# A change to a kernel

A Trainium2 kernel in raw Bass. Each change is traced through the code before it is run; then its result is given, and at the end why.

## The inputs

From the reference program:

~~~python
kernel_name = 'mk_gnn_ffn_d1_gnn_r32_4f9da9'
~~~

The reference program's inputs, by name, type and shape:

~~~text
x: float32 [3125, 256]
src: int32 [53125]
dst: int32 [53125]
L0_gnn_W_self: float32 [256, 256]
L0_gnn_W_neigh: float32 [256, 256]
L0_gnn_b: float32 [256]
L0_ffn_gate_w: float32 [256, 16]
L0_ffn_gate_b: float32 [16]
L0_ffn_w1: float32 [16, 256, 512]
L0_ffn_b1: float32 [16, 512]
L0_ffn_w2: float32 [16, 512, 256]
L0_ffn_b2: float32 [16, 256]
L0_ffn_gamma: float32 [256]
L0_ffn_beta: float32 [256]
~~~

## The kernel

This version passes the check below. Parts that the changes do not touch are left out, as marked.

~~~python
import concourse.bass as bass
from concourse import mybir
from contextlib import ExitStack
N = 3125
D = 256
E = 53125
NEXP = 16
F = 512
EPS = 1e-5
P = 128
KC = D // P
FC = F // P
BT = 125
NB = N // BT
GB = 5
NG = NB // GB
GT = GB * BT
ET = -(-E // P)
TPR = 8
ER = ET // TPR
# ... lines 21 to 24 left out
NIT = ET // RING
LAG = 2
AGGW = N + P + 9
FAR = 1.0e6
NWIN = -(-N // P)
# ... lines 30 to 38 stand in the diff
NTHR = -(-N // P)
def build(nc, x, src, dst, w_self, w_neigh, gnn_b, gate_w, gate_b, w1, b1, w2, b2, gamma, beta, out):
    f32, f16, i32, u32 = mybir.dt.float32, mybir.dt.float16, mybir.dt.int32, mybir.dt.uint32
    ALU = mybir.AluOpType
    ACT = mybir.ActivationFunctionType
    AX = mybir.AxisListType
    ctx = ExitStack()
    with ctx:
        def sb(name, shape, dt=f32):
            return ctx.enter_context(nc.sbuf_tensor(name, shape, dt))
        def sem(name):
            return ctx.enter_context(nc.semaphore(name))
        def dram(name, shape, dt=f32):
            return nc.dram_tensor(name, shape, dt, kind="Internal").ap()
# ... lines 53 to 59 stand in the diff
        AGG = sb("AGG", [P, KC + 1, AGGW])
        ident = sb("ident", [P, P])
        ident16 = sb("ident16", [P, P], f16)
        iota = sb("iota", [P, P])
        iotap = sb("iotap", [P, 1])
        iota16 = sb("iota16", [P, P], f16)
        ones16 = sb("ones16", [P, P], f16)
        bias_one = sb("bias_one", [1, BT])
# ... lines 68 to 71 left out
        gw = sb("gw", [P, KC, NEXP])
        brow = sb("brow", [1, D])
        gb_b = sb("gb_b", [BT, NEXP])
        beta_b = sb("beta_b", [BT, D])
        b1T = sb("b1T", [P, NEXP * FC])
        need = sb("need", [1, ER + 1])
        lg = sb("lg", [BT, NEXP])
        m8 = sb("m8", [BT, 8])
# ... lines 80 to 88 stand in the diff
            a = at[0]
            at[0] += words
            assert at[0] <= ARENA, at[0]
            return arena[:, a:a + words]
        pro = W2[:, :, :, :, :].rearrange("p e s c f -> p (e s c f)").bitcast(f32)
        X = pro[0:BT, 0:NB * D].rearrange("p (b d) -> p b d", d=D)
# ... lines 95 to 130 left out
        hx_x = part(D)
        hT = part(2 * KC * BT // 2).bitcast(f16).rearrange("p (a k t) -> p a k t", a=2, k=KC)
        deg = part(BT)
        meanT = part(KC * BT).rearrange("p (k t) -> p k t", t=BT)
        xx = part(2 * D).rearrange("p (a d) -> p a d", d=D)
        xh = part(D).bitcast(f16).rearrange("p (a d) -> p a d", d=D)
        xtT = part(KC * BT).rearrange("p (k t) -> p k t", t=BT)
        stats = part(6)[0:BT, :]
# ... lines 139 to 147 stand in the diff
        AFTER_GT = N + 1
        ag = [AFTER_GT]
        def spare(words):
            a = ag[0]
            ag[0] += words
            assert ag[0] <= (KC + 1) * AGGW, ag[0]
            return agg_f[:, a:a + words]
        wt = spare(NB * 2)[0:BT, :].rearrange("p (b k) -> p b k", k=2)
        dl = spare(NB)[0:BT, :]
        e1 = spare(NB)[0:BT, :]
        oh2 = spare(NB * 2 * NEXP)[0:BT, :].rearrange("p (b k e) -> p b k e", k=2, e=NEXP)
# ... lines 159 to 175 stand in the diff
        hr = part(2 * F).rearrange("p (s t) -> p s t", t=F)
        hh = part(2 * F // 2).bitcast(f16).rearrange("p (s t) -> p s t", t=F)
        hl = part(2 * F // 2).bitcast(f16).rearrange("p (s t) -> p s t", t=F)
        yo = part(4 * D).rearrange("p (s d) -> p s d", d=D)
        WPLACE = 2 * KC * F + 4 * FC * D
        agg_w = agg_f[:, AFTER_GT:AFTER_GT + WPLACE].bitcast(f16)
# ... lines 182 to 188 stand in the diff
        w2_f = W2[:, :, :, :, :].rearrange("p e s c f -> p (e s c f)").bitcast(f32)
        late = [f[:, s * GB * 2 * D:(s + 1) * GB * 2 * D] for f in (w1_f, w2_f) for s in range(6)]
        XX3 += late[0:NG - 1]
        XX3 = [z.rearrange("p (b a d) -> p b a d", a=2, d=D) for z in XX3]
        late = late[NG - 1:]
        Z = [z.rearrange("p (b k d) -> p b k d", k=2, d=D) for z in late[0:NG]]
        late = late[NG:]
        Y = [late[c // 2][:, c % 2 * GB * D:(c % 2 + 1) * GB * D].rearrange("p (b d) -> p b d", d=D) for c in range(NG)]
# ... lines 197 to 202 left out
        rstd3 = [part(GB)[0:BT, :] for _ in range(2)]
        nmr3 = [part(GB)[0:BT, :] for _ in range(2)]
        tmp3 = [part(GB)[0:BT, :] for _ in range(2)]
        PS = ctx.enter_context(nc.psum_tensor("PS", [P, 8, 512], f32))
        p_agg = [PS[:, b * (KC + 1):(b + 1) * (KC + 1), 0:P] for b in range(2)]
        p_hT = PS[:, 6, 0:KC * P].bitcast(f16).rearrange("p (a k t) -> p a k t", a=2, k=KC)
        p_xT = PS[:, 6, KC * P:2 * KC * P].rearrange("p (k t) -> p k t", t=P)
        p_x1 = PS[0:BT, 7, 0:D]
        p_lg = PS[0:BT, 7, D:D + NEXP]
# ... lines 212 to 218 stand in the diff
        p_sum = [PS[0:BT, 3 * s:3 * s + 3, :].rearrange("p n (h d) -> p (n h) d", d=D) for s in range(2)]
        const_loaded = sem("const_loaded")
        consts_made = sem("consts_made")
        edges_loaded = sem("edges_loaded")
        edge_pads = sem("edge_pads")
        x_loaded = [sem(f"x_loaded{c}") for c in range(NG)]
# ... lines 225 to 236 left out
        dve_step = sem("dve_step")
# ... lines 238 to 245 left out
        adds_done = sem("adds_done")
# ... lines 247 to 250 left out
        w2_hi = sem("w2_hi")
        w2_lo = sem("w2_lo")
# ... lines 253 to 265 left out
        xx_stored = sem("xx_stored")
        xh_stored = sem("xh_stored")
        xtT_made = sem("xtT_made")
        xtT_copied = sem("xtT_copied")
        logits = sem("logits")
        logits_out = sem("logits_out")
# ... lines 272 to 283 stand in the diff
        ohs_made = sem("ohs_made")
        pos_made = sem("pos_made")
        counted = sem("counted")
# ... lines 287 to 293 stand in the diff
        meta_taken = sem("meta_taken")
        w1_copied = sem("w1_copied")
        w2_copied = sem("w2_copied")
        l1_done = sem("l1_done")
# ... lines 298 to 303 left out
        zx_loaded = [sem(f"zx_loaded{q}") for q in range(NG)]
# ... lines 305 to 317 left out
        DMA = 16
        def carry(engine):
            engine.sem_inc(waits_passed, 1)
        def counted_link(engine, signal, base):
            n = [0]
            def link(ins, alone=False):
                n[0] += 1
                ins.then_inc(signal, 1)
                engine.wait_ge(signal, base + n[0])
                if alone:
                    carry(engine)
# ... lines 329 to 337 left out
        def run_item(job, n, ahead, m):
            k = n + ahead
            if m is not None:
                job(k % 4, m + k // 4)
            elif 0 <= k < NITEM:
                job(k % 4, k // 4)
        block = ctx.enter_context(nc.Block())
        SPANS = [(0, LAG, "both", None), (LAG, LAG + 1, "both", "first"), (LAG + 1, NEXP - 1, "both", "block"),
# ... lines 346 to 353 stand in the diff
            rest = E - full * L
            sp.wait_ge(edge_pads, 3)
            for t, a in ((srow, src), (drow, dst), (drow2, dst)):
                sp.dma_start(t[0:full, :], a[0:full * L].rearrange("(r c) -> r c", c=L)).then_inc(edges_loaded, DMA)
                sp.dma_start(t[full:ER, 0:rest], a[full * L:E].rearrange("(r c) -> r c", r=1)).then_inc(edges_loaded, DMA)
            for c in range(NG):
                sp.dma_start(X[:, c * GB:(c + 1) * GB, :], x_b[c]).then_inc(x_loaded[c], DMA)
# ... lines 361 to 368 left out
            for c in range(NG):
# ... lines 370 to 373 left out
                sp.dma_start(h_b[c], H16[:, c * GB:(c + 1) * GB, :, :].rearrange("p b a d -> p b (a d)")).then_inc(h_stored, DMA)
            sp.wait_ge(h_stored, NG * DMA)
            sp.wait_ge(edge_out, 6)
            sp.sem_inc(w1_lo, 1)
            sp.sem_inc(w2_lo, 1)
            sp.sem_inc(hT_made, 1)
            sp.sem_inc(x1_made, 1)
            sp.sem_inc(xx_stored, DMA)
            sp.sem_inc(xh_stored, DMA)
            def block_load(j):
                sp.wait_ge(hT_made, j + 1)
                sp.dma_start(hx_h[0:BT, :, :], h_tab[bass.ds(j * BT, BT), :].rearrange("p (a d) -> p a d", a=2)).then_inc(hxh_loaded, DMA)
                sp.wait_ge(x1_made, j + 1)
                sp.dma_start(hx_x[0:BT, :], x[bass.ds(j * BT, BT), :]).then_inc(hxx_loaded, DMA)
            def block_store(j):
                sp.wait_ge(x1_ready, j + 1)
                sp.dma_start(xx_tab[bass.ds(j * BT, BT), :].rearrange("p (a d) -> p a d", a=2), xx[0:BT, :, :]).then_inc(xx_stored, DMA)
                sp.wait_ge(xt_lo, j + 1)
                carry(sp)
                sp.dma_start(xh_tab[bass.ds(j * BT, BT), :].rearrange("p (a d) -> p a d", a=2), xh[0:BT, :, :]).then_inc(xh_stored, DMA)
            for lo, hi, weights, own in SPANS:
                with sp.Fori(lo, hi) as i:
                    if weights == "both":
                        sp.wait_ge(w1_lo, i + 1)
                        sp.dma_start(wstg1.rearrange("p (k f) -> p k f", f=F),
                                     w1[bass.ds(i, 1), :, :].rearrange("e (k p) f -> p (e k) f", p=P)).then_inc(w1_loaded, DMA)
                        sp.wait_ge(w2_lo, i + 1)
                        sp.dma_start(wstg2.rearrange("p (c d) -> p c d", d=D),
                                     w2[bass.ds(i, 1), :, :].rearrange("e (c p) d -> p (e c) d", p=P)).then_inc(w2_loaded, DMA)
                    if weights == "last w1":
                        sp.wait_ge(w2_lo, NEXP)
                        sp.dma_start(wstg2.rearrange("p (k f) -> p k f", f=F),
                                     w1[NEXP - 1, :, :].rearrange("(k p) f -> p k f", p=P)).then_inc(w1_loaded, DMA)
                    if own:
                        block_load(i - LAG)
                    if own in ("block", "last"):
# ... lines 410 to 443 stand in the diff
            sp.wait_ge(w2_copied, NITEM)
            xx_load(1)
            for s in range(4):
                sp.wait_ge(yo_out[s], NITEM // 4 * DMA)
            for q in range(NG):
                if q >= 2:
                    xx_load(q)
                sp.dma_start(Z[q][0:BT, :, :, :],
                             z_tab[2 * q * GT:2 * (q + 1) * GT, :].rearrange("(b p k) d -> p b k d", p=BT, k=2)).then_inc(zx_loaded[q], DMA)
# ... lines 453 to 455 left out
            sp.wait_ge(out_stored, NG * DMA)
        @block.gpsimd
        def _(pool):
            g = nc.gpsimd
            g.iota(iota[:, :], [[1, P]], base=0, channel_multiplier=0, allow_small_or_imprecise_dtypes=True).then_inc(consts_made, 1)
            g.iota(iotap[:, :], [[0, 1]], base=0, channel_multiplier=1, allow_small_or_imprecise_dtypes=True).then_inc(consts_made, 1)
            g.iota(need[0:1, 1:ER + 1], [[BT, NIT], [0, 2]], base=-BT * (LAG - 1), channel_multiplier=0,
                   allow_small_or_imprecise_dtypes=True).then_inc(consts_made, 1)
            g.memset(ident[:, :], 0.0).then_inc(consts_made, 1)
            g.memset(lower[:, :], 0.0).then_inc(consts_made, 1)
            g.memset(bias_one[:, :], WSS).then_inc(consts_made, 1)
            g.memset(ones16[:, :], 1.0).then_inc(consts_made, 1)
# ... lines 468 to 470 left out
            g.affine_select(out=ident[:, :], in_=ident[:, :], compare_op=ALU.not_equal, fill=1.0,
                            base=0, pattern=[[-1, P]], channel_multiplier=1).then_inc(consts_made, 1)
            g.affine_select(out=lower[:, :], in_=lower[:, :], compare_op=ALU.is_ge, fill=1.0,
                            base=0, pattern=[[-1, BT]], channel_multiplier=1).then_inc(consts_made, 1)
            g.tensor_copy(iota16[:, :], iota[:, :]).then_inc(consts_made, 1)
            pool.wait_ge(consts_made, 11)
            g.tensor_copy(ident16[:, :], ident[:, :]).then_inc(consts_made, 1)
# ... lines 478 to 481 left out
            for c in range(POOL_LOW):
                bs = slice(c * GB, (c + 1) * GB)
                pool.wait_ge(h_hi, c + 1)
                g.tensor_tensor(H16[:, bs, 1, :], H[:, bs, :], H16[:, bs, 0, :], ALU.subtract).then_inc(h_lo, 1)
            pool.wait_ge(h_stored, NG * DMA)
            pool.wait_ge(flag_ready, 1)
            flag = pool.value_load(irregular[0:1, 0:1], min_val=0, max_val=1)
            with pool.If(flag == 1):
                with pool.Fori(0, NWIN) as w:
                    with pool.Fori(0, ER) as r:
                        pool.wait_ge(fb_staged, ER * w + r + 1)
                        carry(pool)
                        for j in range(TPR):
                            g.indirect_dma_start(msg[:, j // QT, j % QT, :, :].rearrange("p a d -> p (a d)"), None, h_tab[:, :],
                                                 bass.IndirectOffsetOnAxis(ap=stage[:, j // QT, j % QT:j % QT + 1], axis=0)
                                                 ).then_inc(fb_gathered[j], DMA)
            with pool.Fori(0, NIT) as i:
                for s in range(QR):
                    pool.wait_ge(stage_ready, QR * i + s + 1)
                    carry(pool)
                    for u in range(QT):
                        g.indirect_dma_start(msg[:, s, u, :, :].rearrange("p a d -> p (a d)"), None, h_tab[:, :],
# ... lines 504 to 536 stand in the diff
                    pool_step(s, m)
            for n in range(NITEM - 4, NITEM):
                pool_step(n)
            def add_x1(q):
                pool.wait_ge(scaled, q + 1)
                g.tensor_tensor(Y[q][0:BT, :, :], Y[q][0:BT, :, :], XX3[q][0:BT, :, 0, :], ALU.add).then_inc(out_ready, 1)
            def add_z(q):
                pool.wait_ge(zx_loaded[q], 2 * DMA)
                for bs in BANKED:
                    g.tensor_tensor(Z[q][0:BT, bs, 0, :], Z[q][0:BT, bs, 0, :], Z[q][0:BT, bs, 1, :], ALU.add).then_inc(z_added, 1)
# ... lines 547 to 553 left out
        def _(act):
            a = nc.scalar
            act.wait_ge(edge_T, 1)
            a.activation(srcT[:, 0:ET].rearrange("p (r j) -> p j r", j=TPR), PS[:, 0:TPR, 0:ER], ACT.Copy).then_inc(edge_out, 1)
            a.activation(relT[:, 0:ET].rearrange("p (r j) -> p j r", j=TPR), PS[:, 0:TPR, P:P + ER], ACT.Copy).then_inc(edge_out, 1)
            a.activation(base_row[0:1, :], PS[0:1, 0, 2 * P:2 * P + ER], ACT.Copy).then_inc(edge_out, 1)
            a.activation(b1T[:, :], PS[:, 2, 2 * P:2 * P + NEXP * FC], ACT.Copy).then_inc(edge_out, 1)
# ... lines 561 to 565 left out
            act.wait_ge(h_stored, NG * DMA)
# ... lines 567 to 575 left out
            def stage_quad(i, s):
                act.wait_ge(quads_done, QR * i + s + 1)
                a.activation(stage[:, s, :], srcT[:, bass.ds(RING * i + QT * s, QT)], ACT.Copy).then_inc(stage_ready, 1)
# ... lines 579 to 581 left out
            def xt_high(j):
                act.wait_ge(xt_made, j + 1)
                act.wait_ge(xh_stored, DMA * (j + 1))
# ... lines 585 to 588 left out
            for lo, hi, weights, first, second in LATE:
                with act.Fori(lo, hi) as i:
# ... lines 591 to 598 left out
                    if weights == "both":
                        act.wait_ge(w1_loaded, DMA * i)
                        a.activation(W1[:, bass.ds(i - 1, 1), 0, :, :].rearrange("p e k f -> p (e k f)"), wstg1, ACT.Copy, scale=WS1).then_inc(w1_hi, 1)
# ... lines 602 to 607 left out
                    if weights == "both":
                        act.wait_ge(w2_loaded, DMA * i)
                        a.activation(W2[:, bass.ds(i - 1, 1), 0, :, :].rearrange("p e c d -> p (e c d)"), wstg2, ACT.Copy, scale=WS2).then_inc(w2_hi, 1)
# ... lines 611 to 622 left out
            a.activation(W2[:, NEXP - 1, 0, :, :].rearrange("p c d -> p (c d)"), wstg3, ACT.Copy, scale=WS2).then_inc(w2_hi, 1)
            act.wait_ge(gT_made, 1)
            a.activation(gT, p_gT[:, 0:NB, 0:BT], ACT.Copy).then_inc(gT_copied, 1)
            def x_out(s, m):
# ... lines 627 to 629 left out
                a.activation(xT[:, s % 2, :, :, :], p_x16[s % 2], ACT.Copy).then_inc(x16_copied, 1)
# ... lines 631 to 640 left out
                n = 4 * m + s
                act.wait_ge(relu_done, n + 3)
                act.wait_ge(l2_done, n + 1)
                a.activation(hh[:, s % 2, :], hr[:, s % 2, :], ACT.Copy).then_inc(hi_split, 1)
# ... lines 645 to 651 stand in the diff
            act.wait_ge(items_ready, 1)
            act.sem_inc(relu_done, 2)
            act.sem_inc(yo_ready, 2)
            act.sem_inc(x16_copied, 4)
            def act_step(n, m=None):
                for job, ahead in ((x_out, 3), (relu, 2), (high, 2), (weigh, 0)):
                    run_item(job, n, ahead, m)
# ... lines 659 to 672 left out
        def _(pe):
# ... lines 674 to 685 left out
            pe.sem_inc(quads_done, QR)
# ... lines 687 to 731 left out
            for lo, hi, weights, own in SPANS:
                with pe.Fori(lo, hi) as i:
                    for s in range(QR):
                        if s % 2 == 0:
                            pe.wait_ge(adds_done, 2 * i + s // 2 + 1)
# ... lines 737 to 752 left out
            gate(NB - 2)
            turn_xt(NB - 1)
            gate(NB - 1)
            pe.wait_ge(ohs_made, 1)
# ... lines 757 to 775 stand in the diff
                ins.then_inc(x16_made, 1)
            def up(s, m):
                n = 4 * m + s
                pe.wait_ge(w1_copied, n + 1)
                pe.wait_ge(x16_copied, n + 5)
                pe.wait_ge(relu_done, n + 1)
                for c in range(FC):
                    terms = [(wa, xa, k) for wa, xa in ((0, 0), (0, 1), (1, 0)) for k in range(KC)]
# ... lines 784 to 797 left out
            pe.wait_ge(items_ready, 1)
            pe.wait_ge(gT_copied, 1)
            pe.sem_inc(l1_done, 2)
            pe.sem_inc(l2_done, 2)
# ... lines 802 to 812 left out
            pe.wait_ge(yo_ready, NITEM + 2)
# ... lines 814 to 826 left out
        def _(dve):
# ... lines 828 to 837 left out
            v.tensor_scalar(drowf, drowf, bmin, None, ALU.subtract).then_inc(rows_ready, 1)
            link(v.tensor_scalar(bmax, bmax, bmin, None, ALU.subtract))
            v.tensor_scalar(bad, bmax, float(P) - 0.5, None, ALU.is_gt).then_inc(rows_ready, 1)
# ... lines 841 to 855 left out
            for c in range(POOL_LOW, NG):
# ... lines 857 to 859 left out
                v.tensor_tensor(H16[:, bs, 1, :], H[:, bs, :], H16[:, bs, 0, :], ALU.subtract).then_inc(h_lo_dve, 1)
            dve.wait_ge(const_loaded, 7 * DMA)
            v.tensor_scalar(wn[:, :, :], wnf, WSS, None, ALU.mult).then_inc(edge_out, 1)
            link(v.tensor_scalar(ws[:, 0, :, :], wsf, WSS, None, ALU.mult))
            v.scalar_tensor_tensor(ws[:, 1, :, :], wsf, WSS, ws[:, 0, :, :], ALU.mult, ALU.subtract).then_inc(edge_out, 1)
# ... lines 865 to 873 left out
            def onehots(r, h, signal):
                v.tensor_tensor(oh[:, h, :, :], iota16[:, :].unsqueeze(1).to_broadcast([P, QT, P]),
                                relT[:, bass.ds(TPR * r + QT * h, QT)].unsqueeze(2).to_broadcast([P, QT, P]),
                                ALU.is_equal).then_inc(signal, 1)
            flag = dve.value_load(irregular[0:1, 0:1], min_val=0, max_val=1)
            with dve.If(flag == 1):
                dve.sem_inc(fb_done, 1)
                dve.sem_inc(fb_moved, 1)
                with dve.Fori(0, NWIN) as w:
                    with dve.Fori(0, ER) as r:
                        dve.wait_ge(fb_moved, 2 * w + 1)
                        base = dve.value_load(base_row[0:1, bass.ds(r, 1)], min_val=0, max_val=N)
# ... lines 886 to 891 left out
                        v.tensor_tensor(win, win, p_agg[0], ALU.add).then_inc(fb_done, 1)
                    dve.wait_ge(fb_done, ER * w + ER + 1)
                    v.tensor_scalar(relT[:, 0:ET], relT[:, 0:ET], -float(P), None, ALU.add).then_inc(fb_moved, 1)
                    v.tensor_scalar(base_row[0:1, :], base_row[0:1, :], float(P), float(N), ALU.add, ALU.min).then_inc(fb_moved, 1)
# ... lines 896 to 898 left out
            def quad_onehots(r, h, ahead):
                if ahead is not None:
                    dve.wait_ge(quads_done, ahead + 1 + QR)
                onehots(r, h, oh_ready)
            def add(i, g):
                r = 2 * i + g
                base = dve.value_load(base_row[0:1, bass.ds(r, 1)], min_val=0, max_val=N)
                dve.wait_ge(quads_done, 2 * r + 2 + QR)
                dve.wait_ge(adds_done, r + 2)
                win = AGG[:, :, bass.ds(base, P)]
                v.tensor_tensor(win, win, p_agg[g], ALU.add).then_inc(adds_done, 1)
            dve.sem_inc(adds_done, 2)
            quad_onehots(0, 0, None)
            quad_onehots(0, 1, None)
            def mean(j):
                link, _ = counted_link(dve, deg_step, 2 * j)
                link(v.tensor_scalar_max(deg, AGG[:, KC, bass.ds(j * BT, BT)], 1.0), alone=True)
                link(v.reciprocal(deg, deg))
                v.tensor_tensor(meanT, AGG[:, 0:KC, bass.ds(j * BT, BT)], deg.unsqueeze(1).to_broadcast([P, KC, BT]),
                                ALU.mult).then_inc(mean_made, 1)
            LN_STEPS = 15
            def x1_norm(j):
# ... lines 921 to 924 left out
                dve.wait_ge(xx_stored, DMA * (j + 1))
                v.scalar_tensor_tensor(x1, p_x1, 1.0 / WSS, hx_x[0:BT, :], ALU.mult, ALU.add).then_inc(x1_made, 1)
# ... lines 927 to 931 left out
                v.tensor_scalar(xt, x1, mv[:, 0:1], rstd, ALU.subtract, ALU.mult).then_inc(xt_made, 1)
                dve.wait_ge(xt_made, j + 1)
                v.tensor_tensor(x1, x1, beta_b[:, :], ALU.add).then_inc(x1_ready, 1)
                dve.sem_inc(ln_step, LN_STEPS - n[0])
            def xt_low(j):
                dve.wait_ge(xt_hi, j + 1)
                v.tensor_tensor(xh[0:BT, 1, :], xx[0:BT, 1, :], xh[0:BT, 0, :], ALU.subtract).then_inc(xt_lo, 1)
            def gate_out(j):
                dve.wait_ge(logits, j + 1)
                v.tensor_tensor(lg[:, :], p_lg, gb_b[:, :], ALU.add).then_inc(logits_out, 1)
                dve.wait_ge(logits_out, j + 1)
# ... lines 943 to 948 left out
                v.tensor_copy(val[:, bass.ds(j, 1), :].rearrange("p b k -> p (b k)"), m8[:, 0:2]).then_inc(top_out, 1)
                dve.wait_ge(top_step, 2 * j + 2)
                v.tensor_copy(idxf[:, bass.ds(j, 1), :].rearrange("p b k -> p (b k)"), i8[:, 0:2]).then_inc(top_out, 1)
            dve.sem_inc(top_out, 2)
            for lo, hi, weights, own in SPANS:
                with dve.Fori(lo, hi) as i:
# ... lines 955 to 957 left out
                    if own:
                        dve.wait_ge(adds_done, 2 * i + 3)
# ... lines 960 to 964 left out
                    if weights == "both":
                        dve.wait_ge(w1_hi, i + 1)
                        w = W1[:, bass.ds(i, 1), :, :, :].rearrange("p e a k f -> p (e a) (k f)")
                        v.scalar_tensor_tensor(w[:, 1, :], wstg1, WS1, w[:, 0, :], ALU.mult, ALU.subtract).then_inc(w1_lo, 1)
                    if weights == "last w1":
                        dve.wait_ge(w1_hi, NEXP)
                        w = W1[:, NEXP - 1, :, :, :].rearrange("p a k f -> p a (k f)")
                        v.scalar_tensor_tensor(w[:, 1, :], wstg2, WS1, w[:, 0, :], ALU.mult, ALU.subtract).then_inc(w1_lo, 1)
# ... lines 973 to 979 left out
                    if weights == "both":
                        dve.wait_ge(w2_hi, i + 1)
                        w = W2[:, bass.ds(i, 1), :, :, :].rearrange("p e a c d -> p (e a) (c d)")
                        v.scalar_tensor_tensor(w[:, 1, :], wstg2, WS2, w[:, 0, :], ALU.mult, ALU.subtract).then_inc(w2_lo, 1)
                    if own and own != "last":
                        x1_norm(i - LAG)
            dve.wait_ge(adds_done, ER + 2)
            mean(NB - 1)
            xt_low(NB - 2)
            gate_out(NB - 2)
# ... lines 990 to 1000 stand in the diff
            dve.wait_ge(top_out, 2 * NB + 2)
            v.tensor_tensor(dl, val[:, :, 1], val[:, :, 0], ALU.subtract).then_inc(delta, 1)
            link(v.tensor_tensor(oh2, iota[0:BT, 0:NEXP].unsqueeze(1).unsqueeze(1).to_broadcast([BT, NB, 2, NEXP]),
                                 idxf[:, :, :].unsqueeze(3).to_broadcast([BT, NB, 2, NEXP]), ALU.is_equal))
            link(v.tensor_tensor(by_expert(ohs), oh2[:, :, 0, :].rearrange("p b e -> p e b"),
                                 oh2[:, :, 1, :].rearrange("p b e -> p e b"), ALU.add))
            link(v.tensor_tensor_scan(incl, keep, ohs, 0.0, ALU.mult, ALU.add))
            v.tensor_tensor(excl, incl, ohs, ALU.subtract).then_inc(ohs_made, 1)
            dve.wait_ge(expd, 1)
# ... lines 1010 to 1066 stand in the diff
                v.tensor_copy(w1e[:, s % 2, :, :, :].rearrange("p a k f -> p (a k f)"),
                              W1[:, bass.ds(e, 1), :, :, :].rearrange("p e a k f -> p (e a k f)")).then_inc(w1_copied, 1)
                if not (isinstance(m, int) and m == 0):
                    dve.wait_ge(l2_done, 4 * (m - 1) + s + 3)
                v.tensor_copy(w2e[:, s, :, :, :].rearrange("p a c d -> p (a c d)"),
                              W2[:, bass.ds(e, 1), :, :, :].rearrange("p e a c d -> p (e a c d)")).then_inc(w2_copied, 1)
            def split(s, m):
# ... lines 1074 to 1083 stand in the diff
                for job, ahead in ((load_w, 3), (split, 2)):
                    run_item(job, n, ahead, m)
            for n in range(-3, 4):
                dve_step_of(n)
            with dve.Fori(1, NITEM // 4 - 1) as m:
# ... lines 1089 to 1093 left out
            link, _ = counted_link(dve, dve_step, base2)
            for q in range(NG + 1):
                if q < NG:
# ... lines 1097 to 1105 left out
                    v.scalar_tensor_tensor(nmr3[s], mv3[s][:, :, 0], -1.0, rstd3[s], ALU.mult, ALU.mult).then_inc(stats_made, 1)
                if q >= 1:
                    y = Y[q - 1][0:BT, :, :]
                    dve.wait_ge(normed, q)
                    v.tensor_tensor(y, y, gamma_b[:, :].unsqueeze(1).to_broadcast([BT, GB, D]), ALU.mult).then_inc(scaled, 1)
# ... lines 1111 to 1127 left out
~~~

## The check

Each version is built for the chip and then run in the instruction-level simulator with its race detector on. The run must end, and the outputs must be finite and agree with the reference within bounds. A version can fail by a data race, a semaphore race, a deadlock, NaN or inf, wrong values, a read of memory that it has not written, or a refusal by the build. The simulator fills memory that was never written with NaN and refuses most reads of bytes that still belong to an earlier tile.

## Change 1, to the kernel above

~~~diff
--- before.py
+++ after.py
@@ -30,9 +30,6 @@
 WSS = 16.0
 WS1 = 16.0
 WS2 = 64.0
-REG = 26 * P
-DUMMY = NEXP * REG
-ROW = D + 2
 NITEM = NEXP + (2 * N - NEXP) // P
 SKIP = 1 << 20
 ARENA = 7680
@@ -53,7 +50,6 @@
         h_tab = dram("h_tab", [N, 2 * D], f16)
         xh_tab = dram("xh_tab", [N, 2 * D], f16)
         xx_tab = dram("xx_tab", [N, 2 * D])
-        xs = dram("xs", [DUMMY + P, ROW])
         z_tab = dram("z_tab", [2 * N, D])
         W1 = sb("W1", [P, NEXP, 2, KC, F], f16)
         W2 = sb("W2", [P, NEXP, 2, FC, D], f16)
@@ -80,9 +76,10 @@
         i8 = sb("i8", [BT, 8], u32)
         val = sb("val", [BT, NB, 2])
         idxf = sb("idxf", [BT, NB, 2])
-        items = sb("items", [1, 2, NITEM], i32)
+        items = sb("items", [1, NITEM + 4], i32)
+        tok_of = sb("tok_of", [P, NITEM + 4], i32)
+        meta_of = sb("meta_of", [P, NITEM + 4, 2])
         irregular = sb("irregular", [1, 1], i32)
-        padrow = sb("padrow", [1, NEXP], i32)
         arena = sb("arena", [P, ARENA])
         at = [0]
         def part(words):
@@ -139,9 +136,10 @@
         mv = part(2)[0:BT, :]
         rstd, *tmp = [stats[:, c:c + 1] for c in range(3)]
         at[0] = 0
-        pay_w = part(NB * ROW)
-        pay = pay_w.rearrange("p (b w) -> p b w", w=ROW)
-        pay_i = pay_w.bitcast(i32).rearrange("p (b w) -> p b w", w=ROW)
+        BK = NB * 2
+        CH = BK // NG
+        oh_row = part(BK * P)[0:BT, :].rearrange("p (j c) -> p j c", c=P)
+        part(50)
         wstg3 = part(KC * F)
         agg_f = AGG[:, :, :].rearrange("p k c -> p (k c)")
         gT = agg_f[0:NEXP, 0:N].rearrange("p (b t) -> p b t", t=BT)
@@ -159,17 +157,21 @@
         prod = spare(NB * 2 * NEXP)[0:BT, :].rearrange("p (b k e) -> p b k e", k=2, e=NEXP)
         gates = spare(NB * NEXP)[0:BT, :].rearrange("p (b e) -> p b e", e=NEXP)
         ohs, incl, excl, keep = [spare(NEXP * NB // 2)[0:BT, :].bitcast(f16) for _ in range(4)]
-        posb = spare(NEXP * NB)[0:BT, :]
+        posb_w = spare(NEXP * NB)
+        posb = posb_w[0:BT, :]
         tokf = spare(NB * 2)[0:BT, :].rearrange("p (b k) -> p b k", k=2)
-        slotf = spare(NB * 2)[0:BT, :].rearrange("p (b k) -> p b k", k=2)
-        sloti = spare(NB * 2)[0:BT, :].bitcast(i32).rearrange("p (b k) -> p b k", k=2)
-        padt = spare(ROW)
-        ebase = spare(NEXP)[0:BT, :]
+        slotf = spare(BK)[0:BT, :]
+        rowf, itemf, wts = [spare(BK)[0:BT, :] for _ in range(3)]
+        sloti = spare(BK)[0:BT, :].bitcast(i32)
+        pv = [spare(CH * 2 * NITEM)[0:BT, :].rearrange("p (j a i) -> p j a i", a=2, i=NITEM) for _ in range(2)]
+        eq = [z.rearrange("p b k e -> p (b k e)")[:, 0:CH * NITEM].rearrange("p (j i) -> p j i", i=NITEM) for z in (prod, oh2)]
+        skip = posb_w[:, 0:NITEM]
         thr = spare(NTHR)
-        cmp1 = spare(NEXP * NTHR).rearrange("p (e k) -> p e k", k=NTHR)
+        cmp1 = posb_w[:, 0:NEXP * NTHR].rearrange("p (e k) -> p e k", k=NTHR)
         cnt, ntile, pincl, cmp2, scr = [spare(NEXP) for _ in range(5)]
         at[0] = 0
-        xsr = part(4 * ROW).rearrange("p (s w) -> p s w", w=ROW)
+        xsr = part(4 * D).rearrange("p (s w) -> p s w", w=D)
+        idx = part(4).bitcast(i32)
         xT = part(2 * 2 * KC * P // 2).bitcast(f16).rearrange("p (s a k t) -> p s a k t", s=2, a=2, k=KC)
         meta = part(4 * 2).rearrange("p (s w) -> p s w", w=2)
         b1e = part(2 * FC).rearrange("p (s c) -> p s c", c=FC)
@@ -182,7 +184,7 @@
         w1e = agg_w[:, 0:4 * KC * F].rearrange("p (s a k f) -> p s a k f", s=2, a=2, k=KC)
         w2e = agg_w[:, 4 * KC * F:2 * WPLACE].rearrange("p (s a c d) -> p s a c d", s=4, a=2, c=FC)
         at[0] = 0
-        part(4 * ROW + 4 * P + 2 * 4 + 2 * FC + 2 * F + 2 * F + 4 * D)
+        part(4 * D + 4 + 4 * P + 2 * 4 + 2 * FC + 2 * F + 2 * F + 4 * D)
         XX3 = [part(GB * 2 * D)]
         a = AFTER_GT + WPLACE
         w1_f = W1[:, :, :, :, :].rearrange("p e s c f -> p (e s c f)").bitcast(f32)
@@ -212,7 +214,8 @@
         p_pos = PS[0:BT, 0, 0:NEXP * NB]
         p_gT = PS[0:NEXP, 1:8, :].rearrange("p n (h t) -> p (n h) t", t=P)
         p_cnt = PS[:, 0, NB * NEXP:(NB + 1) * NEXP]
-        p_item = PS[0:1, 0, 0:2 * P].rearrange("p (a t) -> p a t", t=P)
+        p_item = PS[0:1, 7, 2 * P:2 * P + NITEM]
+        p_meta = PS[:, 0, 0:2 * NITEM].rearrange("p (a i) -> p a i", a=2)
         p_x16 = [PS[:, s, 0:256].bitcast(f16).rearrange("p (a k t) -> p a k t", a=2, k=KC) for s in range(2)]
         p_h = [PS[:, 2 + s, :] for s in range(2)]
         p_y = [PS[:, 4 + s, 0:D] for s in range(2)]
@@ -272,12 +275,18 @@
         top_step = sem("top_step")
         top_out = sem("top_out")
         tok_made = sem("tok_made")
-        pay_loaded = sem("pay_loaded")
-        meta_made = sem("meta_made")
+        slots_made = sem("slots_made")
+        oh_row_made = sem("oh_row_made")
+        pv_made = sem("pv_made")
+        eq_made = sem("eq_made")
+        gate_step = sem("gate_step")
+        chunk_done = sem("chunk_done")
+        tok_of_made = sem("tok_of_made")
+        meta_of_made = sem("meta_of_made")
+        idx_made = sem("idx_made")
         gates_made = sem("gates_made")
         gT_made = sem("gT_made")
         gT_copied = sem("gT_copied")
-        scattered = [sem(f"scattered{h}") for h in range(2)]
         tail_loaded = sem("tail_loaded")
         delta = sem("delta")
         expd = sem("expd")
@@ -287,7 +296,6 @@
         item_cols = sem("item_cols")
         item_T = sem("item_T")
         items_ready = sem("items_ready")
-        padded = sem("padded")
         xs_in = [sem(f"xs_in{s}") for s in range(4)]
         x16_made = sem("x16_made")
         x16_copied = sem("x16_copied")
@@ -346,8 +354,6 @@
                  (NEXP - 1, NEXP, "last w1", "block"), (NEXP, NIT - 1, None, "block"), (NIT - 1, NIT, None, "last")]
         LATE = [(0, 1, None, False, False), (1, LAG + 1, "both", False, False), (LAG + 1, LAG + 2, "both", True, False),
                 (LAG + 2, NEXP, "both", True, True), (NEXP, NEXP + 1, "last w1", True, True), (NEXP + 1, NIT, None, True, True)]
-        HALF_NB = NB // 2
-        PARTS = [range(0, HALF_NB), range(HALF_NB, NB)]
         @block.sync
         def _(sp):
             full = ER - 1
@@ -410,34 +416,17 @@
                         block_store(i - LAG - 1)
             block_load(NB - 1)
             block_store(NB - 2)
-            sp.wait_ge(adds_done, ER + 2)
-            for c in range(NG):
-                if c == NG - 1:
-                    block_store(NB - 1)
-                    sp.wait_ge(logits_out, NB)
-                    sp.wait_ge(xx_stored, (NB + 1) * DMA)
-                sp.wait_ge(xh_stored, (GB * (c + 1) + 1) * DMA)
-                sp.dma_start(pay_w.bitcast(f16).rearrange("p (b w) -> p b w", w=2 * ROW)[0:BT, c * GB:(c + 1) * GB, 0:2 * D],
-                             xh_tab[c * GT:(c + 1) * GT, :].rearrange("(b p) d -> p b d", p=BT)).then_inc(pay_loaded, DMA)
+            block_store(NB - 1)
+            sp.wait_ge(logits_out, NB)
+            sp.wait_ge(xx_stored, (NB + 1) * DMA)
+            sp.wait_ge(xh_stored, (NB + 1) * DMA)
             sp.dma_start(wstg3.rearrange("p (c d) -> p c d", d=D),
                          w2[NEXP - 1, :, :].rearrange("(c p) d -> p c d", p=P)).then_inc(w2_loaded, DMA)
-            sp.wait_ge(items_ready, 1)
-            with sp.Fori(0, NEXP) as e:
-                row = sp.value_load(padrow[0:1, bass.ds(e, 1)], min_val=0, max_val=NEXP * REG - P)
-                sp.dma_start(xs[bass.ds(row, P), :], padt).then_inc(padded, DMA)
-            sp.dma_start(xs[DUMMY:DUMMY + P, :], padt).then_inc(padded, DMA)
-            sp.wait_ge(padded, (NEXP + 1) * DMA)
-            for h in range(2):
-                sp.wait_ge(scattered[h], 2 * len(PARTS[h]) * DMA)
             def xx_load(q):
                 sp.dma_start(XX3[q][0:BT, :, :, :],
                              xx_tab[q * GT:(q + 1) * GT, :].rearrange("(b p) (a d) -> p b a d", p=BT, a=2)).then_inc(zx_loaded[q], DMA)
-            with sp.Fori(0, NITEM // 4) as m:
-                for s in range(4):
-                    row = sp.value_load(items[0:1, 1, bass.ds(4 * m + s, 1)], min_val=0, max_val=DUMMY)
-                    sp.wait_ge(x16_copied, 4 * m + s + 1)
-                    sp.wait_ge(meta_taken, 4 * m + s + 1)
-                    sp.dma_start(xsr[:, s, :], xs[bass.ds(row, P), :]).then_inc(xs_in[s], DMA)
+            sp.wait_ge(w2_lo, NEXP + 1)
+            sp.wait_ge(gT_copied, 1)
             xx_load(0)
             sp.dma_start(b2s, b2).then_inc(tail_loaded, DMA)
             sp.dma_start(gamma_b, gamma.rearrange("(a d) -> a d", a=1).to_broadcast([BT, D])).then_inc(tail_loaded, DMA)
@@ -504,33 +493,45 @@
                                              bass.IndirectOffsetOnAxis(ap=stage[:, s, u:u + 1], axis=0)
                                              ).then_inc(gathered[s], DMA)
             pool.wait_ge(mean_made, NB)
-            g.iota(ebase, [[REG, NEXP]], base=0, channel_multiplier=0, allow_small_or_imprecise_dtypes=True).then_inc(tok_made, 1)
-            g.iota(tokf, [[2 * BT, NB], [1, 2]], base=0, channel_multiplier=2, allow_small_or_imprecise_dtypes=True).then_inc(tok_made, 1)
-            for k in range(2):
-                for h in range(2):
-                    pool.wait_ge(meta_made, 2 * k + h + 1)
-                    if k == 0:
-                        pool.wait_ge(pay_loaded, NG * DMA)
-                    carry(pool)
-                    for b in PARTS[h]:
-                        g.indirect_dma_start(xs[:, :], bass.IndirectOffsetOnAxis(ap=sloti[:, b, k:k + 1], axis=0),
-                                             pay[0:BT, b, :], None).then_inc(scattered[h], DMA)
+            g.iota(tokf, [[2 * BT, NB], [1, 2]], base=1, channel_multiplier=2, allow_small_or_imprecise_dtypes=True).then_inc(tok_made, 1)
+            pool.wait_ge(slots_made, 1)
+            g.tensor_tensor(oh2, oh2, wt.unsqueeze(3).to_broadcast([BT, NB, 2, NEXP]), ALU.mult).then_inc(gate_step, 1)
+            pool.wait_ge(gate_step, 1)
+            g.tensor_tensor(gates, oh2[:, :, 0, :], oh2[:, :, 1, :], ALU.add).then_inc(gates_made, 1)
+            pool.wait_ge(tok_made, 1)
+            tok1 = tokf.rearrange("p b k -> p (b k)")
+            for c in range(NG):
+                js = slice(c * CH, (c + 1) * CH)
+                pool.wait_ge(eq_made, c + 1)
+                if c >= 2:
+                    pool.wait_ge(chunk_done, c - 1)
+                g.tensor_tensor(pv[c % 2][:, :, 0, :], eq[c % 2], tok1[:, js].unsqueeze(2).to_broadcast([BT, CH, NITEM]), ALU.mult).then_inc(pv_made, 1)
+                g.tensor_tensor(pv[c % 2][:, :, 1, :], eq[c % 2], wts[:, js].unsqueeze(2).to_broadcast([BT, CH, NITEM]), ALU.mult).then_inc(pv_made, 1)
+            def fetch(s, m):
+                n = 4 * m + s
+                pool.wait_ge(x16_copied, n + 1)
+                carry(pool)
+                g.tensor_copy(idx[:, s:s + 1], tok_of[:, bass.ds(n, 1)]).then_inc(idx_made, 1)
+                pool.wait_ge(idx_made, n + 1)
+                carry(pool)
+                g.indirect_dma_start(xsr[:, s, :].bitcast(f16), None, xh_tab[:, :],
+                                     bass.IndirectOffsetOnAxis(ap=idx[:, s:s + 1], axis=0)).then_inc(xs_in[s], DMA)
             def take(s, m):
-                pool.wait_ge(xs_in[s], DMA * (m + 1))
                 if not (isinstance(m, int) and m == 0):
                     pool.wait_ge(yo_out[s], DMA * m)
                 carry(pool)
-                g.tensor_copy(meta[:, s, :], xsr[:, s, D:D + 2]).then_inc(meta_taken, 1)
+                g.tensor_copy(meta[:, s, :], meta_of[:, bass.ds(4 * m + s, 1), :].rearrange("p n w -> p (n w)")).then_inc(meta_taken, 1)
             def send(s, m):
                 pool.wait_ge(yo_ready, 4 * m + s + 3)
                 carry(pool)
                 g.indirect_dma_start(z_tab[:, :], bass.IndirectOffsetOnAxis(ap=meta[:, s, 0:1].bitcast(i32), axis=0),
                                      yo[:, s, :], None, bounds_check=2 * N - 1, oob_is_err=False).then_inc(yo_out[s], DMA)
             def pool_step(n, m=None):
-                for job, ahead in ((send, 0), (take, 2)):
+                for job, ahead in ((fetch, 6), (send, 0), (take, 2)):
                     run_item(job, n, ahead, m)
-            pool.sem_inc(meta_taken, 4)
-            for n in range(-2, 4):
+            pool.wait_ge(tok_of_made, 1)
+            pool.wait_ge(meta_of_made, 2)
+            for n in range(-6, 4):
                 pool_step(n)
             with pool.Fori(1, NITEM // 4 - 1) as m:
                 for s in range(4):
@@ -645,7 +646,7 @@
             def weigh(s, m):
                 n = 4 * m + s
                 act.wait_ge(l2_done, n + 3)
-                act.wait_ge(meta_taken, n + 5)
+                act.wait_ge(meta_taken, n + 1)
                 if not (isinstance(m, int) and m == 0):
                     act.wait_ge(yo_out[s], DMA * m)
                 a.activation(yo[:, s, :], p_y[s % 2], ACT.Copy, scale=meta[:, s, 1:2]).then_inc(yo_ready, 1)
@@ -757,19 +758,25 @@
             t.matmul(p_cnt, ones16[0:BT, :], incl.rearrange("p (e b) -> p e b", b=NB)[:, :, NB - 1], start=True, stop=True).then_inc(counted, 1)
             t.matmul(p_pos, lower16[:, :], ohs, start=True, stop=False)
             t.matmul(p_pos, ones16[0:BT, 0:BT], excl, start=False, stop=True).then_inc(pos_made, 1)
+            pe.wait_ge(item_cols, 1)
+            t.transpose(p_item, scr[0:NITEM, 0:1], ident[0:NITEM, 0:NITEM]).then_inc(item_T, 1)
+            for c in range(NG):
+                pe.wait_ge(oh_row_made, c + 1)
+                pe.wait_ge(pv_made, 2 * (c + 1))
+                for j in range(CH):
+                    ins = t.matmul(p_meta, oh_row[:, c * CH + j, :], pv[c % 2][:, j, :, :],
+                                   start=(c == 0 and j == 0), stop=(c == NG - 1 and j == CH - 1))
+                ins.then_inc(chunk_done, 1)
             pe.wait_ge(gates_made, 1)
+            pe.wait_ge(items_ready, 1)
             for b in range(NB):
                 ins = t.transpose(p_gT[:, b, 0:BT], gates[:, b, :], ident[0:BT, 0:BT])
             ins.then_inc(gT_made, 1)
-            pe.wait_ge(item_cols, 1)
-            for c in range(2):
-                ins = t.transpose(p_item[:, c, 0:NITEM], scr[0:NITEM, c:c + 1], ident[0:NITEM, 0:NITEM])
-            ins.then_inc(item_T, 1)
             def turn(s, m):
                 n = 4 * m + s
                 pe.wait_ge(xs_in[s], DMA * (m + 1))
                 pe.wait_ge(x16_copied, n + 3)
-                v = xsr[:, s, 0:D].bitcast(f16).rearrange("p (a k h) -> p a k h", a=2, k=KC)
+                v = xsr[:, s, :].bitcast(f16).rearrange("p (a k h) -> p a k h", a=2, k=KC)
                 for h in range(2):
                     for k in range(KC):
                         ins = t.transpose(p_x16[s % 2][:, h, k, :], v[:, h, k, :], ident16[:, :])
@@ -990,11 +997,9 @@
             dve.wait_ge(mean_made, NB)
             link, n1 = counted_link(dve, dve_step, n0[0])
             by_expert = lambda ap: ap.rearrange("p (e b) -> p e b", b=NB)
-            v.memset(padt, 0.0)
             v.tensor_scalar(thr, iota[:, 0:NTHR], float(P), None, ALU.mult)
             link(v.memset(keep, 1.0))
-            v.memset(by_expert(keep)[:, :, 0], 0.0)
-            link(v.memset(padt.bitcast(i32)[:, D:D + 1], SKIP))
+            link(v.memset(by_expert(keep)[:, :, 0], 0.0))
             x1_norm(NB - 1)
             xt_low(NB - 1)
             gate_out(NB - 1)
@@ -1010,57 +1015,57 @@
             link(v.tensor_scalar_add(dl, e1, 1.0))
             link(v.reciprocal(wt[:, :, 0], dl))
             link(v.tensor_tensor(wt[:, :, 1], e1, wt[:, :, 0], ALU.mult))
-            dve.wait_ge(tok_made, 2)
+            link(v.tensor_scalar(wts, wt.rearrange("p b k -> p (b k)"), 1.0 / WS2, None, ALU.mult))
+            dve.wait_ge(counted, 1)
+            link(v.tensor_copy(cnt, p_cnt))
+            link(v.tensor_tensor(cmp1, cnt.unsqueeze(2).to_broadcast([P, NEXP, NTHR]),
+                                 thr.unsqueeze(1).to_broadcast([P, NEXP, NTHR]), ALU.is_gt))
+            link(v.tensor_reduce(ntile, cmp1, AX.X, ALU.add))
+            link(v.tensor_tensor_scan(pincl, ones16[:, 0:NEXP], ntile, 0.0, ALU.mult, ALU.add))
+            link(v.tensor_tensor(cmp2, pincl, ntile, ALU.subtract))
+            link(v.tensor_scalar(cmp2, cmp2, float(P), None, ALU.mult))
             dve.wait_ge(pos_made, 1)
-            link(v.tensor_tensor(by_expert(posb), by_expert(p_pos), ebase[:, :].unsqueeze(2).to_broadcast([BT, NEXP, NB]), ALU.add))
-            at_of = by_expert(posb).rearrange("p e b -> p b e")
-            def slots(k):
-                link(v.tensor_tensor(prod[:, :, k, :], oh2[:, :, k, :], at_of, ALU.mult))
-                link(v.tensor_reduce(slotf[:, :, k], prod[:, :, k, :], AX.X, ALU.add))
-                link(v.tensor_copy(sloti[:, :, k], slotf[:, :, k]))
-            slots(0)
+            link(v.tensor_tensor(by_expert(posb), by_expert(p_pos), cmp2[0:BT, :].unsqueeze(2).to_broadcast([BT, NEXP, NB]), ALU.add))
+            link(v.tensor_tensor(prod, oh2, by_expert(posb).rearrange("p e b -> p b e").unsqueeze(2).to_broadcast([BT, NB, 2, NEXP]), ALU.mult))
+            link(v.tensor_reduce(slotf.rearrange("p (b k) -> p b k", k=2), prod, AX.X, ALU.add))
+            link(v.tensor_copy(sloti, slotf))
+            link(v.tensor_scalar(sloti, sloti, P.bit_length() - 1, None, ALU.logical_shift_right))
+            link(v.tensor_copy(itemf, sloti))
             dve.wait_ge(quads_done, 2 * ER + QR)
             dve.wait_ge(xx_stored, (NB + 1) * DMA)
             dve.wait_ge(xh_stored, (NB + 1) * DMA)
-            for k in range(2):
-                for h in range(2):
-                    if k == 1:
-                        dve.wait_ge(scattered[h], len(PARTS[h]) * DMA)
-                    bh = slice(PARTS[h][0], PARTS[h][-1] + 1)
-                    v.tensor_copy(pay_i[0:BT, bh, D], tokf[:, bh, k])
-                    v.tensor_scalar(pay[0:BT, bh, D + 1], wt[:, bh, k], 1.0 / WS2, None, ALU.mult).then_inc(meta_made, 1)
-                if k == 0:
-                    slots(1)
-                    link(v.tensor_tensor(prod, oh2, wt.unsqueeze(3).to_broadcast([BT, NB, 2, NEXP]), ALU.mult))
-                    v.tensor_tensor(gates, prod[:, :, 0, :], prod[:, :, 1, :], ALU.add).then_inc(gates_made, 1)
-                    dve.wait_ge(counted, 1)
-                    link(v.tensor_copy(cnt, p_cnt))
-                    link(v.tensor_tensor(cmp1, cnt.unsqueeze(2).to_broadcast([P, NEXP, NTHR]),
-                                         thr.unsqueeze(1).to_broadcast([P, NEXP, NTHR]), ALU.is_gt))
-                    link(v.tensor_reduce(ntile, cmp1, AX.X, ALU.add))
-                    link(v.tensor_tensor_scan(pincl, ones16[:, 0:NEXP], ntile, 0.0, ALU.mult, ALU.add))
-                    link(v.tensor_scalar(cmp2, pincl, iotap[:, :], None, ALU.is_le))
-                    v.tensor_reduce(scr[:, 2:3], cmp2, AX.X, ALU.add)
-                    link(v.tensor_tensor(cmp2, cmp2, pincl, ALU.mult))
-                    link(v.tensor_reduce(scr[:, 3:4], cmp2, AX.X, ALU.max))
-                    link(v.tensor_tensor(scr[:, 4:5], iotap[:, :], scr[:, 3:4], ALU.subtract))
-                    link(v.tensor_scalar(scr[:, 5:6], scr[:, 2:3], float(REG), -float(DUMMY), ALU.mult, ALU.add))
-                    link(v.scalar_tensor_tensor(scr[:, 6:7], scr[:, 4:5], float(P), scr[:, 5:6], ALU.mult, ALU.add))
-                    link(v.tensor_scalar(scr[:, 7:8], scr[:, 2:3], float(NEXP) - 0.5, None, ALU.is_lt))
-                    link(v.tensor_tensor(scr[:, 8:9], scr[:, 6:7], scr[:, 7:8], ALU.mult))
-                    link(v.tensor_scalar_add(scr[:, 1:2], scr[:, 8:9], float(DUMMY)))
-                    v.tensor_scalar_min(scr[:, 0:1], scr[:, 2:3], float(NEXP - 1)).then_inc(item_cols, 1)
-                    v.tensor_tensor(padrow[:, :], cnt[0:1, :], ebase[0:1, :], ALU.add)
+            v.scalar_tensor_tensor(rowf, itemf, -float(P), slotf, ALU.mult, ALU.add).then_inc(slots_made, 1)
+            dve.wait_ge(slots_made, 1)
+            link(v.tensor_scalar(cmp2, pincl, iotap[:, :], None, ALU.is_le))
+            link(v.tensor_reduce(scr[:, 2:3], cmp2, AX.X, ALU.add))
+            v.tensor_scalar_min(scr[:, 0:1], scr[:, 2:3], float(NEXP - 1)).then_inc(item_cols, 1)
+            for c in range(NG):
+                js = slice(c * CH, (c + 1) * CH)
+                if c == 1:
+                    dve.wait_ge(gates_made, 1)
+                if c >= 2:
+                    dve.wait_ge(pv_made, 2 * (c - 1))
+                v.tensor_tensor(eq[c % 2], iota[0:BT, 0:NITEM].unsqueeze(1).to_broadcast([BT, CH, NITEM]),
+                                itemf[:, js].unsqueeze(2).to_broadcast([BT, CH, NITEM]), ALU.is_equal).then_inc(eq_made, 1)
+                v.tensor_tensor(oh_row[:, js, :], iota[0:BT, :].unsqueeze(1).to_broadcast([BT, CH, P]),
+                                rowf[:, js].unsqueeze(2).to_broadcast([BT, CH, P]), ALU.is_equal).then_inc(oh_row_made, 1)
+                if c == 0:
                     dve.wait_ge(item_T, 1)
-                    v.tensor_copy(items[:, :, :], p_item[:, :, 0:NITEM]).then_inc(items_ready, 1)
-                    dve.wait_ge(items_ready, 1)
-                    dve.wait_ge(w2_hi, NEXP)
-                    w = W2[:, NEXP - 1, :, :, :].rearrange("p a c d -> p a (c d)")
-                    v.scalar_tensor_tensor(w[:, 1, :], wstg3, WS2, w[:, 0, :], ALU.mult, ALU.subtract).then_inc(w2_lo, 1)
+                    v.tensor_copy(items[:, 0:NITEM], p_item).then_inc(items_ready, 1)
+            dve.wait_ge(chunk_done, NG)
+            link(v.tensor_scalar(tok_of[:, 0:NITEM], p_meta[:, 0, :], -1.0, 0.0, ALU.add, ALU.max))
+            v.tensor_scalar(tok_of[:, 0:NITEM], tok_of[:, 0:NITEM], 1, None, ALU.logical_shift_right).then_inc(tok_of_made, 1)
+            link(v.tensor_scalar(skip, p_meta[:, 0, :], 0.5, float(SKIP), ALU.is_lt, ALU.mult))
+            v.scalar_tensor_tensor(meta_of[:, 0:NITEM, 0].bitcast(i32), p_meta[:, 0, :], -1.0, skip, ALU.add, ALU.add).then_inc(meta_of_made, 1)
+            v.tensor_copy(meta_of[:, 0:NITEM, 1], p_meta[:, 1, :]).then_inc(meta_of_made, 1)
+            dve.wait_ge(w2_hi, NEXP)
+            w = W2[:, NEXP - 1, :, :, :].rearrange("p a c d -> p a (c d)")
+            v.scalar_tensor_tensor(w[:, 1, :], wstg3, WS2, w[:, 0, :], ALU.mult, ALU.subtract).then_inc(w2_lo, 1)
+            dve.wait_ge(items_ready, 1)
             base2 = n0[0] + n1[0]
             def load_w(s, m):
                 n = 4 * m + s
-                e = dve.value_load(items[0:1, 0, bass.ds(n, 1)], min_val=0, max_val=NEXP - 1)
+                e = dve.value_load(items[0:1, bass.ds(n, 1)], min_val=0, max_val=NEXP - 1)
                 dve.wait_ge(l1_done, n + 1)
                 dve.wait_ge(relu_done, n + 1)
                 v.tensor_copy(b1e[:, s % 2, :], b1T[:, bass.ds(e * FC, FC)])
@@ -1074,10 +1079,7 @@
                 n = 4 * m + s
                 dve.wait_ge(hi_split, n + 1)
                 v.tensor_tensor(hl[:, s % 2, :], hr[:, s % 2, :], hh[:, s % 2, :], ALU.subtract).then_inc(h_split, 1)
-            for h in range(2):
-                dve.wait_ge(scattered[h], 2 * len(PARTS[h]) * DMA)
             dve.wait_ge(gT_made, 1)
-            dve.wait_ge(padded, (NEXP + 1) * DMA)
             dve.wait_ge(w2_lo, NEXP + 1)
             dve.sem_inc(h_split, 2)
             def dve_step_of(n, m=None):
~~~

### Trace

1. The hunks, in order.
   - Constants `REG`, `DUMMY`, `ROW` and DRAM `xs` go.
   - `items` becomes `[1, NITEM + 4]`. New: `tok_of [P, NITEM + 4]`, `meta_of [P, NITEM + 4, 2]`. `padrow` goes.
   - Arena: `oh_row` replaces `pay_w`. Spare: `rowf`, `itemf`, `wts`, `pv`, aliases `eq`, `skip`, `cmp1`.
   - Late arena: `xsr` narrows, `idx` is added.
   - PSUM: `p_item` moves to bank 7, `p_meta` takes bank 0.
   - Semaphores: nine in, five out.
   - SP: payload loads, pad stores, item loads and the `adds_done` wait go; two waits come in.
   - Pool: gates, `pv`, `fetch`; `take` reads `meta_of`.
   - ACT: `weigh` waits `n + 1`.
   - PE: one-hot matmuls, new order of transposes.
   - DVE: slots, chunks, `tok_of`, `meta_of`, `load_w` index.

2. Constants: NITEM = 16 + 6234 // 128 = 64, NB = 25, BK = 50, CH = 10, NTHR = 25. Arena: 6400 + 50 + 1024 = 7474, under 7680, with `wstg3` still at 6450. Spare words from `wt`: 100 + 1600 + 400 + 800 + 400 + 50 + 50 + 150 + 50 + 2560 + 25 + 80 = 6265, so `ag` ends at 9391, under 9786. Late arena: 1024 + 4 + 512 + 8 + 8 + 1024 + 512 + 512 + 1024 = 4628, which equals the new `part(...)`. Named SBUF grows by 512 bytes per partition; the total cannot be formed.

3. Does `wstg3` land on live ring data now that SP's `adds_done` wait is gone? SP still waits `logits_out, NB`. DVE's `gate_out(NB - 1)` follows `dve.wait_ge(adds_done, ER + 2)`, so the order survives through DVE.

4. Slot arithmetic. `cmp2` = 128 × exclusive tile count; `posb` adds the position; `sloti >> 7` is the item; `rowf` = slot − 128 × item. `tokf` starts at 1, so an empty cell sums to 0. Token 1 + 250b + 2p + k gives `(x - 1) >> 1` = 125b + p. An empty cell gets row 0 in `tok_of` and 2^20 − 1 in `meta_of`, which the bounds check of `send` drops. The values are right for columns 0..63.

5. Chunk ring. For c = 2, DVE waits `pv_made, 2` before rewriting `eq[0]`; Pool waits `chunk_done, 1` before `pv[0]`; PE waits `pv_made, 6` and `oh_row_made, 3`. For c = 1, `gates_made` protects `oh2`. For c = 4 the counts are 6, 3, 10 and 5. This ring is closed. `oh_row` overwrites old block scratch only after `quads_done`, `xx_stored` and `xh_stored`.

6. PSUM. `p_meta` overwrites `p_pos` in bank 0 after linked DVE reads, since `oh_row_made` comes later. `p_gT` reaches bank 7 only after `items_ready`. PE's `turn` rewrites bank 0 only after `xs_in[0]`, which follows Pool's `pool.wait_ge(meta_of_made, 2)`. One place is looser: DVE now waits `counted` and copies `p_cnt` (bank 0, columns 400..415) before waiting `pos_made`, while PE goes on writing `p_pos` in bank 0. The Trainium skill's PSUM page names bank × quadrant, not address, as what two engines must not share at once. Four linked DVE operations stand between `ohs_made` and that read, so an overlap in time is possible rather than certain. The order is not enforced by a semaphore.

7. Early tail loads. `xx_load(0)` covers arena 4628..7187, over `oh_row` and `wstg3`. SP waits `w2_lo, NEXP + 1` = 17: one from SP plus 16. The last increment follows DVE's `chunk_done, NG` and reads `wstg3` itself. Both uses are over. The places of `b2s` and `gamma_b` are in left-out lines.

8. Late copies. `load_w` fills words 3126..9269 after `gT_made` and after all chunks. Pool's reads of `eq` and `tok1` precede `pv_made`, hence `chunk_done`. Nothing old is still read there.

9. Start of the item pipeline. `for n in range(-6, 4)` issues fetches 0..9. Fetch 0 waits `x16_copied` 1, and ACT gives 4 in advance. Fetch 4 waits 5, which is `x_out(0)`, fed by fetch 0. `take(0)` makes `meta_taken` 1, as `weigh(0)` now asks. There is no cycle at the start.

10. Middle trip, m = 7, s = 0: `fetch` has k = 6, so `job(2, 8)`, n = 34; it waits `x16_copied` 35, item 30's copy, whose turn has then finished reading slot 2. `idx[:, 2]` was read by gather 30, complete through `xs_in`. This is sound.

11. Does the last trip stay within 64 items? The loop is `pool.Fori(1, NITEM // 4 - 1)`, so m = 1..14; the tail `range(NITEM - 4, NITEM)` confirms that it covers steps 4..59. In `run_item`, a given m skips the test `0 <= k < NITEM`. With ahead 6, m = 14 and s = 2 give k = 8, `job(0, 16)`, n = 64; s = 3 gives `job(1, 16)`, n = 65. The other Pool jobs reach only 61 and 59.

12. Does something stop `fetch(0, 16)`? It waits `x16_copied, 65`, which is the initial 4 plus copies 0..60; `x_out(60)` belongs to ACT step 57, whose inputs were already fetched, so the wait passes. Then `g.tensor_copy(idx[:, s:s + 1], tok_of[:, bass.ds(n, 1)])` reads column 64. The tensor has 68 columns, so the address is legal.

13. Who wrote column 64? `tok_of` is a new name, so every writer is in the diff: both DVE writes go to `tok_of[:, 0:NITEM]`, columns 0..63. No memset touches it, and it is its own SBUF tensor. The copy therefore reads never-written fill. The gather that follows uses those bits as row numbers into `xh_tab` of 3125 rows, and unlike `send` it carries no `bounds_check`. Nothing later consumes slots 64 and 65, but the read and the gather run anyway.

14. Weighing: the unordered bank 0 read in step 6 is possible and depends on how overlap is judged. The read of `tok_of` columns 64 and 65 happens on every schedule, with an out-of-range gather behind it. The forecast is a failure by a read of unwritten memory or an out-of-bounds access in the last trip of Pool's loop.

Verdict before the run: it reads memory that it has not written, or goes out of bounds (chance of passing: 6 in 100).

### Result

The version failed with a data race.

~~~text
PsumBankConflict: PSUM bank conflict (core 0): DVE READ(PS) and the earlier PE WRITE(PS) both use PSUM bank 0, partitions 0-31, and nothing orders them: the earlier instruction is PE instruction #2527 and engine DVE is only synchronized with PE instructions through #2525.
Prior Instruction I-2336 :  PE Matmult out=[dt.float32@PS_set:[[4096, 125], [1, 400]]] in=[dt.float16@AGG_set+11252:[[19572, 125], [1, 400]], dt.float16@ones16_set:[[128, 125], [1, 125]]] start_tensor_calc=False stop_tensor_calc=True tile_size=(128, 128) tile_position=(0, 0)  update:S[pos_made]++1
Current Instruction I-4455 : DVE TensorCopy wait:S[counted]>=1 out=[dt.float32@AGG_set+9311:[[9786, 128], [1, 16]]] in=[dt.float32@PS_set+400:[[4096, 128], [1, 16]]]  update:S[dve_step]++1
~~~

## Trying a fix

Step 6 found this. I-4455 is the `p_cnt` copy, columns 400..415 of bank 0, waiting only for `counted`. I-2336, PE's #2527, writes `p_pos` there, past #2525. The DVE copy needs `pos_made`; waiting there covers every later bank 0 read.

~~~diff
--- before.py
+++ after.py
@@ -1018,4 +1018,5 @@
             link(v.tensor_scalar(wts, wt.rearrange("p b k -> p (b k)"), 1.0 / WS2, None, ALU.mult))
             dve.wait_ge(counted, 1)
+            dve.wait_ge(pos_made, 1)
             link(v.tensor_copy(cnt, p_cnt))
             link(v.tensor_tensor(cmp1, cnt.unsqueeze(2).to_broadcast([P, NEXP, NTHR]),
@@ -1025,5 +1026,4 @@
             link(v.tensor_tensor(cmp2, pincl, ntile, ALU.subtract))
             link(v.tensor_scalar(cmp2, cmp2, float(P), None, ALU.mult))
-            dve.wait_ge(pos_made, 1)
             link(v.tensor_tensor(by_expert(posb), by_expert(p_pos), cmp2[0:BT, :].unsqueeze(2).to_broadcast([BT, NEXP, NB]), ALU.add))
             link(v.tensor_tensor(prod, oh2, by_expert(posb).rearrange("p e b -> p b e").unsqueeze(2).to_broadcast([BT, NB, 2, NEXP]), ALU.mult))
@@ -1053,4 +1053,5 @@
                     dve.wait_ge(item_T, 1)
                     v.tensor_copy(items[:, 0:NITEM], p_item).then_inc(items_ready, 1)
+            link(v.memset(tok_of[:, NITEM:NITEM + 4], 0))
             dve.wait_ge(chunk_done, NG)
             link(v.tensor_scalar(tok_of[:, 0:NITEM], p_meta[:, 0, :], -1.0, 0.0, ALU.add, ALU.max))
~~~

PE needs nothing from DVE between `counted` and `pos_made`, so the moved wait orders the bank without a cycle. The patch also zeroes `tok_of` columns 64..67, because fetches 64 and 65 of steps 11 to 13 would show next; the linked memset precedes `tok_of_made`, and both gathers then read row 0. The new link is counted in `n1`. Remaining risks are the two unawaited gathers and left-out lines. Chance of passing: 77 in 100.

The patched version passed the check.

The run confirms that waiting for `pos_made` before the `p_cnt` copy cures the bank conflict, though not on a chip. It gives up the overlap of the tile counting with the `p_pos` matmuls. "covers every later bank 0 read" is false: the `p_meta` reads need `chunk_done`. The memset was not tested alone. Fetches 64 and 65 still gather unused rows; a lookahead of 4 in place of 6 for `fetch` in `pool_step` would keep the last trip within item 63.

## Why change 1 failed

PSUM is ordered by bank and 32-partition quadrant, not by column: the rule is on the Trainium skill's PSUM page. A wait on a matmul's semaphore says nothing of matmuls issued after it. Before the change, DVE waited for `pos_made` first and for `counted` later, so both `p_pos` matmuls were over before it read either region of the bank.

On a chip, a TensorE write and a VectorE read that overlap in one bank and quadrant raise `PSUM_COLLISION`, and the read mostly returns wrong data. Whether these two meet is not run: the `expd` wait and four linked operations delay DVE, and no semaphore keeps them apart.

The trace in hindsight. Step 6 found the exact pair and the missing semaphore, then called it "possible rather than certain" because "Four linked DVE operations stand between". It took an overlap in time as what decides. The check lists a race detector, and the message asks only whether something orders the pair, which nothing does on any schedule.

Step 14 therefore ranked the faults wrongly. The bank 0 read runs before any item is fetched.

The arithmetic of steps 11 to 13 holds: with ahead 6, m = 14 reaches n = 64 and 65, while the change writes `tok_of` only in columns 0..63. No run showed that fault by itself, since the race stopped the first one. In the patched version the memset fills columns 64..67 with 0 before `tok_of_made`, so both fetches read written memory and gather row 0.

To carry over. When a change moves a PSUM read ahead of a wait, list every matmul issued after the one whose semaphore it still waits on and not itself made to wait for the read, and compare banks and partition groups, not columns. A missing order is enough for the race detector, however many operations seem to fill the gap.
